# A change to a kernel

A Trainium2 kernel in raw Bass for eight cores. Each change is traced through the code before it is run; then its result is given, and at the end why.

## The inputs

From the reference program:

~~~python
kernel_name = 'mk_flamingo_gated_d1_seqx_r4_c58f4e'
~~~

The reference program's inputs, by name, type and shape, before any split over the cores:

~~~text
x: float32 [4, 1024, 256]
ctx_1024: float32 [4, 77, 256]
mask_BxS2_ff1: float32 [4, 77]
g_xattn: float32 [1]
g_ffn: float32 [1]
L0_xattn_wq: float32 [256, 256]
L0_xattn_wk: float32 [256, 256]
L0_xattn_wv: float32 [256, 256]
L0_xattn_ln_gamma: float32 [256]
L0_xattn_ln_beta: float32 [256]
L0_xattn_dense_w: float32 [256, 256]
L0_xattn_dense_b: float32 [256]
L0_ffn_wqkv: float32 [2, 256, 1536]
L0_ffn_q_scale: float32 [2, 64]
L0_ffn_k_scale: float32 [2, 64]
L0_ffn_wo: float32 [2, 512, 256]
L0_ffn_ln_g: float32 [2, 256]
L0_ffn_ln_b: float32 [2, 256]
L0_ffn_w1: float32 [2, 256, 1364]
L0_ffn_b1: float32 [2, 1364]
L0_ffn_w2: float32 [2, 682, 256]
L0_ffn_b2: float32 [2, 256]
~~~

## The kernel

This version passes the check below. Parts that the changes do not touch are left out, as marked.

~~~python
from contextlib import ExitStack
import numpy as np
import concourse.bass as bass
from concourse import mybir
from concourse.alu_op_type import AluOpType as ALU
ACT = mybir.ActivationFunctionType
AX = mybir.AxisListType
F32 = mybir.dt.float32
BF16 = mybir.dt.bfloat16
F32R = mybir.dt.float32r
P = 128
D = 256
DC = D // P
NB, S = 4, 1024
CTX = 77
LAYERS = 2
# ... lines 17 to 22 left out
H, HD = 8, 64
INNER = H * HD
# ... lines 25 to 32 left out
T = 6
# ... lines 34 to 40 left out
XG = 2
NXG = QT // XG
W1_PIECES = 4
YG = 2
NYG = T // YG
def position_tables(first_token):
    half = np.arange(0, HD, 2, dtype=np.float32)
# ... lines 48 to 53 left out
    scale = (base[None, :] ** power[:, None]).astype(np.float32)
    scale = np.concatenate([scale, scale], -1)
# ... lines 56 to 78 left out
COL_W = COL["b1"] + LAYERS * 2 * NM
def program(nc, ctx_in, x_seq, x_own, xw_in, dw, rows_in, cols_in, kv_rows_in, wqkv, wo, w1, w2,
            tables_in, masks_in, blocks_in, ident_in, out):
    ctx = ExitStack()
    with ctx:
        place = {"": -(-nc.sbuf_base // 64) * 64}
        def sb(name, shape, dt=F32, over=None, skip=0):
            words = int(np.prod(shape[1:])) * (2 if dt == BF16 else 4) // 4
            place[name] = place[over] + 4 * skip if over else place[""]
            if not over:
                place[""] += -(-words * 4 // 32) * 32
            return nc.alloc_sbuf_tensor_at(name, shape, dt, offset=place[name])
# ... lines 91 to 94 left out
        state = sb("state", [P, T, D])
        x1 = sb("x1", [P, T, D])
        ident = sb("ident", [P, P])
        identb = sb("identb", [P, P], BF16)
        rows = sb("rows", [P, ROW_W])
        cols = sb("cols", [P, COL_W])
        tanh_g = sb("tanh_g", [P, 2])
# ... lines 102 to 116 left out
        tab = sb("tab", [P, LAYERS, T, 2, 2, HD])
        mask_sb = sb("mask_sb", [P, 2, 2, P], BF16)
        XW = T * P + 2
        xT = sb("xT", [P, 2, DC, XW], F32R)
        probs = sb("probs", [P, 2, 4, 2 * P])
        pT = sb("pT", [P, 2, 4, 2, P])
        kH = sb("kH", [P, HP, T, P], F32R)
        spare = sb("spare", [P, HP * T * P])
        kL = sb("kL", [P, HP, T, P], F32R)
        values = sb("values", [P, T, INNER])
        sq = sb("sq", [P, 2, INNER])
        ssum = sb("ssum", [P, 2 * H])
        rn = sb("rn", [P, 2, 2 * H])
        khat = sb("khat", [P, INNER])
        rot = sb("rot", [P, 2, 2, INNER])
        qS = sb("qS", [P, 2, HP, P], F32R)
        negmax = sb("negmax", [P, 2, H])
        rowmax = sb("rowmax", [P, 2, H])
        lsum = sb("lsum", [P, 2, H])
        linv = sb("linv", [P, H])
        linv_wide = sb("linv_wide", [P, INNER], over="spare")
        oraw = sb("oraw", [P, HP, P], over="spare", skip=INNER)
# ... lines 139 to 150 left out
        hid = sb("hid", [P, NM, NMAX], over="values", skip=INNER)
        hidl = sb("hidl", [P, NM, NMAX], F32R, over="hid")
        hidh = sb("hidh", [P, NM, NMAX], F32R, over="probs")
        gel = sb("gel", [P, 2, NMAX], over="probs", skip=NM * NMAX)
        minus_half = sb("minus_half", [P, 8])
        ones = sb("ones", [P, P])
        ps = [ctx.enter_context(nc.psum_tensor(f"ps{i}", [P, 512], F32)) for i in range(8)]
# ... lines 158 to 165 stand in the diff
        cmv = sb("cmv", [CTX, 2, 2])
        cve = sb("cve", [CTX, 2])
        crs = sb("crs", [CTX, 2])
        xq = sb("xq", [P, QT, D], over="kL")
        xT_all = sb("xT_all", [P, DC, S], over="probs")
        qn = sb("qn", [P, 2 * XG, D], over="onorm")
        qTs = sb("qTs", [P, DC, QT, P], over="values")
# ... lines 173 to 177 left out
        ctx_sb = sb("ctx_sb", [CTX, D], over="kH", skip=3328)
# ... lines 179 to 183 left out
        st_of, mv_of, ve_of, rs_of, nm_of = (
# ... lines 185 to 187 left out
        d_ctx, d_xw, d_rows, d_cols, d_own, d_dense, d_blocks, d_small, d_attn_w, d_output_w, d_tab, d_ffn_w, d_out = sems(
            "d_ctx d_xw d_rows d_cols d_own d_dense d_blocks d_small d_attn_w d_output_w d_tab d_ffn_w d_out")
        d_xq = [sem(f"d_xq{k}") for k in range(NXG)]
        d_xkv = sem("d_xkv")
        d_kv_rows = sem("d_kv_rows")
        d_ident = sem("d_ident")
        d_tab1 = sem("d_tab1")
        d_shifted = [sem(f"d_shifted{t}") for t in range(T)]
        consts_set, vp_ones, column_zeroed, tanh_done, folded, tab_ready = sems(
            "consts_set vp_ones column_zeroed tanh_done folded tab_ready")
        attn_hi, attn_lo, attn_lo_pool, w1_rounded, w1_split, w2_rounded, w2_split = sems(
            "attn_hi attn_lo attn_lo_pool w1_rounded w1_split w2_rounded w2_split")
        ctxT_ps, ctxT_ready, means_set, weights_mean, wq_centred, ctx_projected, ctx_stats, ctx_moments, ctx_var, ctx_rstd, ctx_normed, ctx_features = sems(
            "ctxT_ps ctxT_ready means_set weights_mean wq_centred ctx_projected ctx_stats ctx_moments ctx_var ctx_rstd ctx_normed ctx_features")
        key_values_ps, key_values_ready = sems("key_values_ps key_values_ready")
        st_done, mv_done, ve_done, rs_done, std_inverted, normed = (
# ... lines 204 to 206 left out
        beta_added, xT_ps, xT_ready, queries_ps, xqT_ps, relu_ready, qprime_ready, attended, dense_b_set = sems(
            "beta_added xT_ps xT_ready queries_ps xqT_ps relu_ready qprime_ready attended dense_b_set")
        z_sums_ready, z_ready, att_ready, attT_ps, attT_ready, dense_done, y_centred, x1_ready, x_ready = sems(
            "z_sums_ready z_ready att_ready attT_ps attT_ready dense_done y_centred x1_ready x_ready")
        halo_normed, ones_set, x1_gated, tab1_ready = sems("halo_normed ones_set x1_gated tab1_ready")
        hT_ps, hT_ready, hTlo_ready, v_proj, k_proj, q_proj, v_ready = sems(
            "hT_ps hT_ready hTlo_ready v_proj k_proj q_proj v_ready")
        k_squared, k_summed, k_clipped, k_inverted = sems("k_squared k_summed k_clipped k_inverted")
        q_squared, q_summed, q_clipped, q_inverted = sems("q_squared q_summed q_clipped q_inverted")
# ... lines 216 to 238 left out
        def row(name, width, at=0, parts=P):
            return rows[0:parts, ROW[name] + at:ROW[name] + at + width]
        def col(name, at=0, width=1, parts=P):
            return cols[0:parts, COL[name] + at:COL[name] + at + width]
# ... lines 243 to 245 left out
            return ps[5] if t else ps[0]
        def kT_bank(t):
# ... lines 248 to 253 stand in the diff
            return ps[4 + k % 2]
        def xqT_bank(k):
# ... lines 256 to 275 left out
        def _(sp):
            x_view = x_seq.rearrange("(a i m) d -> i a m d", i=2, m=QT)
            def load_x(k):
                for i in range(2):
                    sp.dma_start(xq[i * P // 2:(i + 1) * P // 2, k * XG:(k + 1) * XG, :], x_view[i, :, k * XG:(k + 1) * XG, :])\
                      .then_inc(d_xq[k], 16)
# ... lines 282 to 298 stand in the diff
                sp.dma_start(wo_in, wo[l].rearrange("(c p) n -> p c n", p=P)).then_inc(d_output_w, 16)
            def load_ffn_weights(l):
                sp.dma_start(w1_in, w1[l].rearrange("(c p) n -> p c n", p=P)).then_inc(d_ffn_w, 16)
                sp.dma_start(w2_in[0:MC, 0:NM - 1, :], w2[l][0:MC * (NM - 1), :].rearrange("(m p) n -> p m n", p=MC))\
                  .then_inc(d_ffn_w, 16)
                sp.dma_start(w2_in[0:MW[-1], NM - 1, :], w2[l][MC * (NM - 1):HID, :]).then_inc(d_ffn_w, 16)
            def load_shifted(l, t):
                half = slice(P, D)
                sp.wait_ge(x_attn, q_before(l, t) + 1)
                if l:
                    sp.wait_ge(hn_ready, q_before(l - 1, t) + 1)
                sp.dma_start(shifted[1:P - 1, t, :], state[0:P - 2, t, half]).then_inc(d_shifted[t], 16)
# ... lines 311 to 316 stand in the diff
            sp.dma_start(tab[:, 1, :, :, :, :], tables_in).then_inc(d_tab1, 16)
            for l in range(LAYERS):
                for t in range(1, T):
                    load_shifted(l, t)
                    if t == T - 3 and l + 1 < LAYERS:
                        sp.wait_ge(q_proj, q_before(l, T - 1) + 1)
                        load_qkv_weights(l + 1)
                if l + 1 < LAYERS:
                    load_output_weights(l + 1)
                    sp.wait_ge(x_ready, T + OWN * (l + 1))
                    load_ffn_weights(l + 1)
            out_view = out.rearrange("(w p) d -> p w d", p=P)
            for t in range(1, T):
                sp.wait_ge(summed_out, t)
                sp.dma_start(out_view[:, t - 1, :], x1[:, t, :]).then_inc(d_out, 16)
            sp.wait_ge(d_out, 16 * OWN)
        @block.gpsimd
        def _(pool):
# ... lines 335 to 337 left out
            pool.memset(f32(xT[:, 1, 1, 0:1]), 0.0).then_inc(column_zeroed, 1)
            pool.memset(minus_half[:, :], -0.5).then_inc(consts_set, 1)
            pool.wait_ge(consts_set, 1)
            def inverse_std(t, k, done):
                pool.wait_ge(ve_done[t], k + 1)
                pool.tensor_tensor(rs_of[t, k][:, :], ve_of[t, k][:, :], minus_half[:, 0:NORM_TILES[t][0]], ALU.pow)\
                    .then_inc(done, 1)
            def rstd_and_shift(t, k):
                inverse_std(t, k, std_inverted[t])
# ... lines 347 to 373 stand in the diff
                pool.tensor_tensor(rn[:, t % 2, c], ssum[:, c], minus_half[:, 0:H], ALU.pow).then_inc(inverted, 1)
            def invert_k(l, t):
                invert_norms(t, kv_before(l, t), 0, k_clipped, k_inverted)
            def invert_q(l, t):
                invert_norms(t, q_before(l, t), 1, q_clipped, q_inverted)
            def rotate_keys(l, t):
# ... lines 380 to 382 left out
                src = khat[:, :].rearrange("p (h d) -> p h d", h=H)
                pool.tensor_tensor(rot[:, 1, 0, :].rearrange("p (h d) -> p h d", h=H), src,
# ... lines 385 to 387 left out
                for a in range(2):
                    ins = pool.tensor_tensor(
                        dst[:, :, 1 - a, :], src[:, :, a, :],
                        tab[:, l, t:t + 1, 1, 1, a * 32:a * 32 + 32].to_broadcast((P, H, 32)), ALU.mult)
                ins.then_inc(k_prod, 1)
            def split_w1(l, piece, pieces):
                width = DC * 2 * HID // pieces
                part = slice(piece * width, (piece + 1) * width)
# ... lines 396 to 412 left out
            def group_rstd(l, g):
                n = len(GROUPS[g])
                pool.wait_ge(ffn_var, l * NG + g + 1)
                pool.tensor_tensor(frs[:, 0:n], fve[:, 0:n], minus_half[:, 0:n], ALU.pow).then_inc(ffn_rstd, 1)
# ... lines 417 to 420 left out
            def add_b2(l, g):
                for t in GROUPS[g]:
# ... lines 423 to 425 left out
                    pool.tensor_tensor(state[:, t, :], state[:, t, :], row("b2", D, l * D), ALU.add).then_inc(b2_added, 1)
            def split_hid(l, g):
                width = len(GROUPS[g]) * P
                for m in range(NM):
                    pool.wait_ge(hid_hi, (l * NG + g) * NM + m + 1)
# ... lines 431 to 449 stand in the diff
                for t in range(1, T):
                    if t == T - 1:
                        group_rstd(l, 0)
                    if t > 1 or l:
# ... lines 454 to 463 stand in the diff
                    if t == 4:
                        split_w2(l)
# ... lines 466 to 478 left out
        def _(act):
            def copy_ctxT():
                act.wait_ge(ctxT_ps, 1)
                act.activation(ctxT[:, :, 0:CTX], ps[6][:, 0:D].rearrange("p (c t) -> p c t", c=DC)[:, :, 0:CTX],
                               ACT.Copy).then_inc(ctxT_ready, 1)
            def normalise(t, k, src, dst):
                for j in range(NORM_TILES[t][0]):
                    act.wait_ge(rs_done[t], k + 1)
                    act.activation(dst(j), src(j), ACT.Identity, bias=nm_of[t, k][:, j:j + 1],
                                   scale=rs_of[t, k][:, j:j + 1]).then_inc(normed[t], 1)
            def x_in(k):
                act.wait_ge(xT_ps, k + 1)
                act.activation(xT_all[:, :, k * XG * P:(k + 1) * XG * P], xT_bank(k)[:, :].rearrange("p (c t) -> p c t", c=DC),
                               ACT.Copy).then_inc(xT_ready, 1)
            def q_in(k):
                normalise("lnq", k, lambda j: ps[k][:, j * D:(j + 1) * D], lambda j: qn[:, k % 2 * XG + j, :])
            def q_out(k):
                act.wait_ge(xqT_ps, k + 1)
                act.wait_ge(d_cols, 16)
                for c in range(DC):
                    act.activation(qTs[:, c, k * XG:(k + 1) * XG, :],
                                   xqT_bank(k)[:, c * D:(c + 1) * D].rearrange("p (j t) -> p j t", j=XG),
                                   ACT.Relu, bias=col("q_beta", c), scale=col("q_gamma", c)).then_inc(relu_ready, 1)
            def round_attn(l):
                act.wait_ge(d_attn_w, (l + 1) * 16)
                for loaded, hi, _ in attn_parts()[0:3]:
                    act.activation(hi, loaded, ACT.Copy).then_inc(attn_hi, 1)
            def round_output(l):
                act.wait_ge(d_output_w, (l + 1) * 16)
# ... lines 508 to 527 stand in the diff
                act.wait_ge(attT_ps, n + 1)
                act.activation(attT[:, :, 4 * n:4 * n + 4, :],
                               att_bank(n)[:, :].rearrange("p (h i a) -> p i h a", h=4, i=2), ACT.Copy).then_inc(attT_ready, 1)
            def inner_input(k):
                for j in range(YG):
                    t = k * YG + j
# ... lines 534 to 547 stand in the diff
                act.wait_ge(k_summed, n)
                act.wait_ge(k_proj, n + 1)
                act.activation(sq[:, 0, :], k_bank(t)[:, :], ACT.Square).then_inc(k_squared, 1)
            def square_q(l, t):
                n = q_before(l, t)
                act.wait_ge(q_summed, n)
                act.wait_ge(q_prod, n + 1)
                act.activation(sq[:, 1, :], ps[4][:, :], ACT.Square).then_inc(q_squared, 1)
            def copy_v(l, t):
                act.wait_ge(v_proj, kv_before(l, t) + 1)
                act.activation(values[:, value_slot(l, t), :], v_bank(t)[:, :], ACT.Copy).then_inc(v_ready, 1)
            def round_q(l, t):
                act.wait_ge(qT_ps, q_before(l, t) + 1)
                act.activation(qS[:, 0, :, :], ps[4][:, :].rearrange("p (h t) -> p h t", h=HP), ACT.Copy).then_inc(q_hi, 1)
            def round_k(l, t):
                act.wait_ge(kT_ps, kv_before(l, t) + 1)
                act.activation(kH[:, :, t, :], kT_bank(t)[:, :].rearrange("p (h t) -> p h t", h=HP), ACT.Copy)\
                   .then_inc(k_hi, 1)
            def exps(l, t, a):
                n = q_before(l, t)
                act.wait_ge(pT_ps, 2 * n)
                for i in range(4):
                    h = 4 * a + 2 * (i % 2) + i // 2
                    act.wait_ge(bias_ready, 4 * n + 2 * a + i // 2 + 1)
                    act.activation(probs[:, a, i, :], ps[2 * a + i // 2][:, (i % 2) * D:(i % 2 + 1) * D], ACT.Exp,
                                   scale=rn[:, t % 2, H + h:H + h + 1], bias=negmax[:, t % 2, h:h + 1],
                                   accum_out=lsum[:, t % 2, h:h + 1]).then_inc(exped, 1)
            def copy_pT(l, t, a):
# ... lines 576 to 578 left out
                for i in range(2):
                    ins = act.activation(pT[:, a, 2 * i:2 * i + 2, :, :],
                                         ps[2 * a + i][:, :].rearrange("p (h b q) -> p h b q", h=2, b=2), ACT.Copy)
                ins.then_inc((pTA_ready, pTB_ready)[a], 1)
            def copy_o(l, t):
# ... lines 584 to 586 left out
                act.activation(oraw[:, :, :], ps[7][:, :].rearrange("p (h t) -> p h t", h=HP), ACT.Copy).then_inc(o_copied, 1)
            def step(l, t):
                if t > 1:
                    copy_o(l, t - 1)
                exps(l, t, 0)
                square_k(l, t + 1)
# ... lines 593 to 598 stand in the diff
                round_q(l, t + 1)
                round_k(l, t + 1)
                if t + 2 < T:
                    copy_v(l, t + 2)
            def copy_hnT(l, g):
                act.wait_ge(expanded, (l * NG + g) * 2 * NM)
                for c in range(DC):
                    act.wait_ge(hnT_ps, (l * NG + g) * DC + (DC if g == 0 else c + 1))
                    act.activation(hnT[:, c, 0:group_width(g)], hnT_bank(g, c), ACT.Identity,
                                   bias=col("ln", l * 2 * DC + DC + c), scale=col("ln", l * 2 * DC + c)).then_inc(hnT_ready, 1)
            def gelu(l, g, m):
                act.wait_ge(expanded, (l * NG + g) * 2 * NM + 2 * m + (2 if g == 0 else 1))
                act.wait_ge(hid_ready, (l * NG + g) * NM + (m - 1 if m else 0))
                act.activation(gel[0:MW[m], m % 2, 0:group_width(g)], hidden_bank(g, m, 0)[0:MW[m]], ACT.Gelu,
                               bias=col("b1", l * 2 * NM + NM + m, parts=MW[m])).then_inc(gelu_ready, 1)
            act.preload_act_table_set("natural_log_exp_and_others")
# ... lines 615 to 639 stand in the diff
                copy_hnT(l, 0)
                exps(l, T - 1, 0)
# ... lines 642 to 663 left out
        def _(pe):
# ... lines 665 to 670 left out
            def transposes_context():
                pe.wait_ge(d_ident, 16)
                pe.wait_ge(d_ctx, 16)
                for c in range(DC):
                    mm = pe.transpose(ps[6][:, c * P:c * P + CTX], ctx_sb[:, c * P:(c + 1) * P], ident[0:CTX, 0:CTX])
                mm.then_inc(ctxT_ps, 1)
# ... lines 677 to 686 left out
            def project_context():
                pe.wait_ge(ctxT_ready, 1)
                pe.wait_ge(d_xkv, 16)
                for c in range(DC):
                    mm = pe.matmul(ps[6][0:CTX, :], ctxT[:, c, 0:CTX], xw[:, c, D:3 * D], start=(c == 0), stop=(c == DC - 1))
                mm.then_inc(ctx_projected, 1)
            def key_values():
                pe.wait_ge(ctx_features, 2)
                for c in range(DC):
                    mm = pe.matmul(ps[6][:, c * KVC:(c + 1) * KVC], kp[:, c * P:(c + 1) * P], vp[:, c, :],
                                   start=True, stop=True)
                mm.then_inc(key_values_ps, 1)
            def queries(k):
                pe.wait_ge(wq_centred, 1)
                pe.wait_ge(xT_ready, k + 1)
                for j in range(XG):
                    for c in range(DC):
                        mm = pe.matmul(ps[k][:, j * D:(j + 1) * D], xT_all[:, c, (k * XG + j) * P:(k * XG + j + 1) * P],
                                       wq_c[:, c, :], start=(c == 0), stop=(c == DC - 1))
                mm.then_inc(queries_ps, 1)
            def transposes_q(k):
                pe.wait_ge(*((relu_ready, DC * (k - 1)) if k > 1 else (xT_ready, k + XG + 1)))
                for j in range(XG):
                    pe.wait_ge(normed["lnq"], XG * k + j + 1)
                    for c in range(DC):
                        mm = pe.transpose(xqT_bank(k)[:, c * D + j * P:c * D + (j + 1) * P],
                                          qn[:, k % 2 * XG + j, c * P:(c + 1) * P], ident[:, :])
                mm.then_inc(xqT_ps, 1)
# ... lines 715 to 730 left out
            def set_dense_b(k):
                pe.wait_ge(d_rows, 16)
                for t in range(k * YG, (k + 1) * YG):
                    pe.matmul(y_bank(t), ident[:, :], row("dense_b", D), start=(t % YG == 0), stop=False)
            def dense():
                heads = P // ROWS_OF_HEAD
                pe.wait_ge(d_dense, 16)
                for t in range(T):
                    pe.wait_ge(attT_ready, t // 2 + 1)
                    for c in range(DC):
                        mm = pe.matmul(y_bank(t),
                                       attT[:, c, t * heads:(t + 1) * heads, :].rearrange("p h a -> p (h a)"),
                                       dw_sb[:, c, :], start=False, stop=(c == DC - 1 and t % YG == YG - 1))
# ... lines 744 to 761 stand in the diff
            transposes_q(3)
            attend(1)
# ... lines 764 to 772 left out
            def transpose_h(l, t, after, count):
                pe.wait_ge(x_ready, inputs_ready(l, t))
# ... lines 775 to 781 stand in the diff
                for c in range(DC):
                    at = t * P + 1 - c
                    for n, (a, b) in enumerate(HALF_SPLIT):
                        mm = pe.matmul(bank[:, :], xT[:, a, c, at:at + P], wqkv_s[b][:, c, i * INNER:(i + 1) * INNER],
                                       start=(c == n == 0), stop=(c == DC - 1 and n == 2))
                mm.then_inc(done, 1)
# ... lines 788 to 799 left out
            def transpose_q(l, t):
                pe.wait_ge(q_prod, q_before(l, t) + 1)
                pe.wait_ge(q_squared, q_before(l, t) + 1)
                transpose_rotated(l, 0, ps[4], qT_ps)
# ... lines 804 to 909 left out
            def contract(l, g, j):
                t = GROUPS[g][j]
                for m in range(NM):
                    pe.wait_ge(hid_lo, (l * NG + g) * NM + m + 1)
                    for k, (a, b) in enumerate(HALF_SPLIT):
                        mm = pe.matmul(output_bank(t), (hidh, hidl)[a][0:MW[m], m, j * P:(j + 1) * P],
# ... lines 916 to 932 stand in the diff
                for t in range(1, T - 1):
# ... lines 934 to 991 left out
        def _(dve):
# ... lines 993 to 1023 left out
            def context_stats():
                dve.wait_ge(ctx_projected, 1)
                for i in range(2):
                    dve.bn_stats(cst[:, i, :], ps[6][0:CTX, i * D:(i + 1) * D]).then_inc(ctx_stats, 1)
                dve.wait_ge(ctx_stats, 2)
                for i in range(2):
                    dve.bn_aggr(cmv[:, i, :], cst[:, i, :]).then_inc(ctx_moments, 1)
                dve.wait_ge(ctx_moments, 2)
                dve.tensor_scalar(cve[:, :], cmv[:, :, 1], EPS6, None, ALU.add).then_inc(ctx_var, 1)
            def context_centred():
                dve.wait_ge(d_kv_rows, 16)
                for i in range(2):
                    dve.scalar_tensor_tensor(out=kvh[:, i, :], in0=ps[6][0:CTX, i * D:(i + 1) * D], scalar=cmv[:, i, 0:1],
                                             in1=kv_rows[:, 0, :], op0=ALU.subtract, op1=ALU.mult).then_inc(ctx_normed, 1)
            def context_features():
                dve.wait_ge(ctx_rstd, 1)
                dve.wait_ge(ctx_normed, 2)
                for i in range(2):
                    dve.scalar_tensor_tensor(out=kvh[:, i, :], in0=kvh[:, i, :], scalar=crs[:, i:i + 1],
                                             in1=kv_rows[:, 1, :], op0=ALU.mult, op1=ALU.add).then_inc(ctx_normed, 1)
                dve.wait_ge(d_cols, 16)
                dve.wait_ge(ctx_normed, 4)
                dve.tensor_scalar(kp[:, :], kvh[:, 0, :], 0.0, EPS6, ALU.max, ALU.add).then_inc(ctx_normed, 1)
                em = col("mask", parts=CTX)
                dve.wait_ge(vp_ones, 1)
                dve.tensor_scalar(vp[:, :, 0:P], kvh[:, 1, :].rearrange("p (c e) -> p c e", c=DC), em, None, ALU.mult)\
                   .then_inc(ctx_features, 1)
                dve.wait_ge(ctx_normed, 5)
                dve.tensor_scalar(kp[:, :], kp[:, :], em, None, ALU.mult).then_inc(ctx_features, 1)
            def mask_key_values():
                dve.wait_ge(key_values_ps, 1)
                dve.wait_ge(d_blocks, 16)
                dve.tensor_tensor(kvs[:, :, :], ps[6][:, 0:DC * KVC].rearrange("p (c n) -> p c n", c=DC),
                                  blocks[:, :, :], ALU.mult).then_inc(key_values_ready, 1)
            def add_eps(k):
                dve.wait_ge(relu_ready, DC * (k + 1))
                part = qTs[:, :, XG * k:XG * (k + 1), :]
                dve.tensor_scalar(part, part, EPS6, None, ALU.add).then_inc(qprime_ready, 1)
            def divide(k):
# ... lines 1063 to 1069 left out
                part = zinv[:, XG * k:XG * (k + 1), :]
                dve.reciprocal(part, part).then_inc(z_ready, 1)
                dve.wait_ge(z_ready, k + 1)
                for j in range(XG):
                    n = XG * k + j
                    dve.tensor_tensor(
# ... lines 1076 to 1078 left out
                        ALU.mult).then_inc(att_ready, 1)
            def y_stats(k):
                dve.wait_ge(dense_done, (k + 1) * YG)
                stats("lno", k, lambda j: y_bank(k * YG + j), EPS6)
            def centre(k):
                for j in range(YG):
                    t = k * YG + j
# ... lines 1086 to 1092 stand in the diff
                    t = k * YG + j
                    dve.scalar_tensor_tensor(out=x1[:, t, :], in0=x1[:, t, :], scalar=rs_of["lno", k][:, j:j + 1],
                                             in1=state[:, t, :], op0=ALU.mult, op1=ALU.add).then_inc(x1_ready, 1)
                dve.wait_ge(x1_ready, (k + 1) * YG)
                stats("lnf", k, lambda j: x1[:, k * YG + j, :], EPS5)
            def scale_tables():
                dve.wait_ge(d_tab, 16)
                for i in range(2):
                    scale = row("qk_scale", HD, i * HD).unsqueeze(1)
                    for a in range(2):
                        ins = dve.tensor_tensor(tab[:, 0, :, i, a, :], tab[:, 0, :, i, a, :],
                                                scale.to_broadcast((P, T, HD)), ALU.mult)
                ins.then_inc(tab_ready, 1)
# ... lines 1106 to 1138 stand in the diff
                dve.wait_ge(on_ready, n + 1)
                dve.tensor_copy(oT[:, 0, :, :], onorm[:, :, :]).then_inc(oT_ready, 1)
                dve.wait_ge(oT_ready, n + 1)
                dve.tensor_tensor(oT[:, 1, :, :], onorm[:, :, :], f32(oT[:, 0, :, :]), ALU.subtract).then_inc(oTlo_ready, 1)
            def sum_squares(l, n, half, squared, summed, clipped):
                c = slice(half * H, half * H + H)
                dve.wait_ge(squared, n + 1)
                dve.tensor_reduce(ssum[:, c], sq[:, half, :].rearrange("p (h d) -> p h d", h=H), AX.X, ALU.add)\
                   .then_inc(summed, 1)
                dve.wait_ge(summed, n + 1)
                dve.wait_ge((k_inverted, q_inverted)[half], n)
                dve.tensor_scalar(ssum[:, c], ssum[:, c], 1e-24, (1.0, 1.0 / 64.0)[half], ALU.max, ALU.mult)\
                   .then_inc(clipped, 1)
            def sum_k(l, t):
                sum_squares(l, kv_before(l, t), 0, k_squared, k_summed, k_clipped)
            def sum_q(l, t):
                sum_squares(l, q_before(l, t), 1, q_squared, q_summed, q_clipped)
            def rotate(l, t, i, src, done):
                dve.tensor_tensor(rot[:, i, 0, :].rearrange("p (h d) -> p h d", h=H), src.rearrange("p (h d) -> p h d", h=H),
                                  tab[:, l, t:t + 1, i, 0, :].to_broadcast((P, H, HD)), ALU.mult)
                dst = rot[:, i, 1, :].rearrange("p (h a e) -> p h a e", h=H, a=2)
                src = src.rearrange("p (h a e) -> p h a e", h=H, a=2)
                for a in range(2):
                    ins = dve.tensor_tensor(
                        dst[:, :, 1 - a, :], src[:, :, a, :],
                        tab[:, l, t:t + 1, i, 1, a * 32:a * 32 + 32].to_broadcast((P, H, 32)), ALU.mult)
# ... lines 1165 to 1172 stand in the diff
            def rotate_halo_keys():
                dve.wait_ge(khat_ready, 1)
                rotate(0, 0, 1, khat[:, :], k_prod)
            def normalise_keys(l, t):
                n = kv_before(l, t)
                dve.wait_ge(k_inverted, n + 1)
                dve.wait_ge(k_prod, n)
                dve.tensor_tensor(khat[:, :].rearrange("p (h d) -> p h d", h=H),
                                  k_bank(t)[:, :].rearrange("p (h d) -> p h d", h=H),
                                  rn[:, t % 2, 0:H].unsqueeze(2).to_broadcast((P, H, HD)), ALU.mult).then_inc(khat_ready, 1)
            def split_q(l, t):
                dve.wait_ge(q_hi, q_before(l, t) + 1)
                dve.tensor_tensor(qS[:, 1, :, :], ps[4][:, :].rearrange("p (h t) -> p h t", h=HP), f32(qS[:, 0, :, :]),
                                  ALU.subtract).then_inc(q_lo, 1)
# ... lines 1187 to 1226 left out
            def group_var(l, g):
# ... lines 1228 to 1232 left out
                dve.tensor_scalar(fve[:, 0:n], fmv[:, 0:n, 1], EPS5, None, ALU.add).then_inc(ffn_var, 1)
            def group_apply(l, g):
# ... lines 1235 to 1237 left out
                for j, t in enumerate(GROUPS[g]):
                    dve.tensor_scalar(hn[:, j, 0:P], state[:, t, 0:P], fmv[:, j, 0:1], frs[:, j:j + 1],
                                      ALU.subtract, ALU.mult)
                    dve.tensor_scalar(hn[:, j, P:D], shifted[:, t, :], fmv[:, j, 0:1], frs[:, j:j + 1],
                                      ALU.subtract, ALU.mult).then_inc(hn_ready, 1)
            def step(l, t):
# ... lines 1244 to 1246 left out
                row_max(l, t, 1)
                if t == T - 2:
# ... lines 1249 to 1254 stand in the diff
                rotate_queries(l, t + 1)
                if t > 1:
                    add_to_state(l, t - 1)
                sum_q(l, t + 1)
# ... lines 1259 to 1283 left out
            def add_output(l, t):
                n = q_before(l, t)
                if l + 1 < LAYERS:
                    dve.wait_ge(b2_added, n + 1)
                    dve.wait_ge(contracted, n + 1)
                    dve.tensor_tensor(state[:, t, :], output_bank(t), state[:, t, :], ALU.add).then_inc(x_ready, 1)
                else:
                    dve.wait_ge(x1_gated, t)
                    dve.wait_ge(contracted, n + 1)
                    dve.scalar_tensor_tensor(out=x1[:, t, :], in0=output_bank(t), scalar=tanh_g[:, 1:2],
                                             in1=x1[:, t, :], op0=ALU.mult, op1=ALU.add).then_inc(summed_out, 1)
            def gate_state(l, t):
                dve.wait_ge(b2_added, q_before(l, t) + 1)
                dve.scalar_tensor_tensor(out=x1[:, t, :], in0=state[:, t, :], scalar=tanh_g[:, 1:2], in1=x1[:, t, :],
                                         op0=ALU.mult, op1=ALU.add).then_inc(x1_gated, 1)
            def split_attn(l, i):
                loaded, hi, lo = attn_parts()[i]
                dve.wait_ge(attn_hi, 4 * l + i + 1)
# ... lines 1302 to 1328 stand in the diff
                    step(l, t)
                t = T - 1
# ... lines 1331 to 1382 left out
def kernel(x, ctx_1024, mask_BxS2_ff1, g_xattn, g_ffn, L0_xattn_wq, L0_xattn_wk, L0_xattn_wv, L0_xattn_ln_gamma,
# ... lines 1384 to 1403 left out
    for core in range(NCORES):
# ... lines 1405 to 1410 left out
        xw = np.concatenate([by_head(np.asarray(w)) for w in (L0_xattn_wq, L0_xattn_wk, L0_xattn_wv)], 1)
        gamma_h, beta_h = by_head(gamma), by_head(beta)
        halo = np.full((P, 1), 1.0 if second else 0.0, np.float32)
# ... lines 1414 to 1433 left out
~~~

## The check

Each version is built for the chip and then run in the instruction-level simulator with its race detector on. The run must end, and the outputs must be finite and agree with the reference within bounds. A version can fail by a data race, a semaphore race, a deadlock, NaN or inf, wrong values, a read of memory that it has not written, or a refusal by the build. The simulator fills memory that was never written with NaN and refuses most reads of bytes that still belong to an earlier tile. The race detector takes semaphore waits and drains, with what follows from them, as order. Queue order serves between TensorE's matmuls and transposes, except in the row-tile case below; on another engine it does not order a compute instruction's write after an earlier compute instruction's read, whatever the distance. It also counts as data races, when nothing orders them, two engines on one PSUM bank and 32-partition quadrant, reads included; two matmuls from different row tiles of one tiling mode into one bank and quadrant; and two Pool instructions in which different Q7 cores both read or both write the same 16 partitions, the cores being counted from each operand's start partition. A wait on an engine's compute instruction covers its earlier compute instructions. Most reads of SBUF or PSUM bytes last written under another tensor's name are refused, padding included.

## Change 1, to the kernel above

~~~diff
--- before.py
+++ after.py
@@ -158,8 +158,8 @@
         xw = sb("xw", [P, DC, 3 * D], over="kH", skip=3840)
         dw_sb = sb("dw_sb", [P, DC, D], over="kH", skip=5376)
         kv_rows = sb("kv_rows", [CTX, 2, D], over="kL", skip=QT * D)
-        gT = sb("gT", [P, D], over="sq")
-        bT = sb("bT", [P, D], over="sq", skip=D)
+        gT = sb("gT", [P, D], over="values", skip=(T - 1) * INNER)
+        bT = sb("bT", [P, D], over="values", skip=(T - 1) * INNER + D)
         blocks = sb("blocks", [P, DC, KVC], over="kL", skip=QT * D + 2 * D)
         kvs = sb("kvs", [P, DC, KVC], over="sq", skip=2 * D)
         cst = sb("cst", [CTX, 2, 6])
@@ -248,6 +248,8 @@
             return ps[5] if t else ps[2]
         def v_bank(t):
             return ps[6] if t else ps[1]
+        def hT_bank(t):
+            return ps[6] if t else ps[1]
         def linv_bank(t):
             return ps[4] if t + 1 < T else ps[5]
         def xT_bank(k):
@@ -282,17 +284,18 @@
             load_x(0)
             sp.dma_start(ident[:, :], ident_in).then_inc(d_ident, 16)
             sp.dma_start(xw[:, :, 0:D], xw_in[:, :, 0:D]).then_inc(d_xw, 16)
+            sp.dma_start(ctx_sb[:, :], ctx_in).then_inc(d_ctx, 16)
             load_x(1)
-            sp.dma_start(ctx_sb[:, :], ctx_in).then_inc(d_ctx, 16)
+            sp.dma_start(xw[:, :, D:3 * D], xw_in[:, :, D:3 * D]).then_inc(d_xkv, 16)
+            sp.dma_start(kv_rows[:, :, :], kv_rows_in.partition_broadcast(CTX)).then_inc(d_kv_rows, 16)
+            sp.dma_start(cols[:, :], cols_in).then_inc(d_cols, 16)
             load_x(2)
-            sp.dma_start(xw[:, :, D:3 * D], xw_in[:, :, D:3 * D]).then_inc(d_xkv, 16)
             load_x(3)
-            sp.dma_start(cols[:, :], cols_in).then_inc(d_cols, 16)
-            sp.dma_start(kv_rows[:, :, :], kv_rows_in.partition_broadcast(CTX)).then_inc(d_kv_rows, 16)
             sp.dma_start(blocks[:, :, :], blocks_in).then_inc(d_blocks, 16)
             sp.dma_start(rows[:, :], rows_in.partition_broadcast(P)).then_inc(d_rows, 16)
             sp.dma_start(dw_sb[:, :, :], dw.rearrange("(c p) n -> p c n", p=P)).then_inc(d_dense, 16)
-            sp.dma_start(state[:, :, :], x_own.rearrange("(w p) d -> p w d", p=P)).then_inc(d_own, 16)
+            def load_own():
+                sp.dma_start(state[:, :, :], x_own.rearrange("(w p) d -> p w d", p=P)).then_inc(d_own, 16)
             def load_qkv_weights(l):
                 sp.dma_start(wqkv_in, wqkv[l].rearrange("(c p) n -> p c n", p=P)).then_inc(d_attn_w, 16)
             def load_output_weights(l):
@@ -311,6 +314,7 @@
                 sp.dma_start(shifted[P - 1:P, t, :], state[P - 2:P - 1, t, half]).then_inc(d_shifted[t], 16)
                 sp.dma_start(shifted[0:1, t, :], state[P - 1:P, t - 1, half]).then_inc(d_shifted[t], 16)
             load_qkv_weights(0)
+            load_own()
             sp.dma_start(tab[:, 0, :, :, :, :], tables_in).then_inc(d_tab, 16)
             load_output_weights(0)
             load_ffn_weights(0)
@@ -347,27 +351,45 @@
                 pool.wait_ge(std_inverted[t], k + 1)
                 pool.tensor_tensor(nm_of[t, k][:, :], nm_of[t, k][:, :], rs_of[t, k][:, :], ALU.mult)\
                     .then_inc(rs_done[t], 1)
+            pool.wait_ge(ctx_var, 1)
+            pool.tensor_tensor(crs[:, :], cve[:, :], minus_half[0:CTX, 0:2], ALU.pow).then_inc(ctx_rstd, 1)
             rstd_and_shift("lnq", 0)
             rstd_and_shift("lnq", 1)
-            pool.wait_ge(ctx_var, 1)
-            pool.tensor_tensor(crs[:, :], cve[:, :], minus_half[0:CTX, 0:2], ALU.pow).then_inc(ctx_rstd, 1)
             rstd_and_shift("lnq", 2)
             rstd_and_shift("lnq", 3)
-            pool.wait_ge(folded, 1)
-            pool.wait_ge(d_own, 16)
-            for t in range(T):
-                pool.tensor_tensor(state[:, t, :], state[:, t, :], bT[:, :], ALU.add).then_inc(beta_added, 1)
+            def add_beta(tiles):
+                pool.wait_ge(folded, 1)
+                pool.wait_ge(d_own, 16)
+                for t in tiles:
+                    pool.tensor_tensor(state[:, t, :], state[:, t, :], bT[:, :], ALU.add).then_inc(beta_added, 1)
+            def scale_tables(l, tiles, done):
+                pool.wait_ge((d_tab, d_tab1)[l], 16)
+                pool.wait_ge(d_rows, 16)
+                for i in range(2):
+                    part = tab[:, l, tiles, i, :, :]
+                    scale = row("qk_scale", HD, (l * 2 + i) * HD).unsqueeze(1).unsqueeze(1)
+                    ins = pool.tensor_tensor(part, part, scale.to_broadcast((P, tiles.stop - tiles.start, 2, HD)), ALU.mult)
+                ins.then_inc(done, 1)
             def split_attn(l, which):
                 for i in which:
                     loaded, hi, lo = attn_parts()[i]
                     pool.wait_ge(attn_hi, 4 * l + i + 1)
                     pool.tensor_tensor(lo, loaded, f32(hi), ALU.subtract).then_inc(attn_lo_pool, 1)
-            split_attn(0, (2, 1, 0))
+            split_attn(0, (1,))
+            add_beta((0, 1))
+            split_attn(0, (0,))
             inverse_std("lno", 0, rs_done["lno"])
+            scale_tables(0, slice(0, 2), tab_ready)
+            inverse_std("lnf", 0, std_inverted["lnf"])
+            pool.wait_ge(std_inverted["lnf"], 1)
+            pool.wait_ge(d_cols, 16)
+            pool.tensor_tensor(rs_of["lnf", 0][:, 0:1], rs_of["lnf", 0][:, 0:1], col("halo"), ALU.mult).then_inc(halo_normed, 1)
+            pool.wait_ge(halo_normed, 1)
+            pool.tensor_tensor(nm_of["lnf", 0][:, :], nm_of["lnf", 0][:, :], rs_of["lnf", 0][:, :], ALU.mult)\
+                .then_inc(rs_done["lnf"], 1)
             inverse_std("lno", 1, rs_done["lno"])
-            rstd_and_shift("lnf", 0)
-            inverse_std("lno", 2, rs_done["lno"])
-            rstd_and_shift("lnf", 1)
+            add_beta((2, 3))
+            split_attn(0, (2,))
             def invert_norms(t, n, half, clipped, inverted):
                 c = slice(half * H, half * H + H)
                 pool.wait_ge(clipped, n + 1)
@@ -431,19 +453,9 @@
                     pool.tensor_tensor(hidl[0:MW[m], m, 0:width], hid[0:MW[m], m, 0:width],
                                        f32(hidh[0:MW[m], m, 0:width]), ALU.subtract).then_inc(hid_lo, 1)
             invert_k(0, 0)
-            rstd_and_shift("lnf", 2)
             invert_k(0, 1)
-            split_attn(0, (3,))
+            rstd_and_shift("lnf", 1)
             pool.wait_ge(ones_set, 1)
-            pool.wait_ge(tab_ready, 1)
-            def scale_tables(l):
-                pool.wait_ge(d_tab1, 16)
-                for i in range(2):
-                    scale = row("qk_scale", HD, (l * 2 + i) * HD).unsqueeze(1)
-                    for a in range(2):
-                        ins = pool.tensor_tensor(tab[:, l, :, i, a, :], tab[:, l, :, i, a, :],
-                                                 scale.to_broadcast((P, T, HD)), ALU.mult)
-                ins.then_inc(tab1_ready, 1)
             for l in range(LAYERS):
                 if l:
                     pool.wait_ge(tab1_ready, 1)
@@ -454,10 +466,14 @@
                         invert_k(l, t)
                     rotate_keys(l, t)
                     invert_q(l, t)
-                    if l and t == 1:
+                    if t == 1:
+                        if l == 0:
+                            scale_tables(0, slice(2, T), tab_ready)
+                            add_beta((4, 5))
+                            inverse_std("lno", 2, rs_done["lno"])
+                            rstd_and_shift("lnf", 2)
+                            scale_tables(1, slice(0, T), tab1_ready)
                         split_attn(l, (3,))
-                    if l == 0 and t == 1:
-                        scale_tables(1)
                     if t in (2, 3):
                         split_w1(l, 2 * t - 4, W1_PIECES)
                         split_w1(l, 2 * t - 3, W1_PIECES)
@@ -508,20 +524,20 @@
                 for loaded, hi, _ in attn_parts()[3:4]:
                     act.activation(hi, loaded, ACT.Copy).then_inc(attn_hi, 1)
             x_in(0)
+            copy_ctxT()
             x_in(1)
-            copy_ctxT()
+            q_in(0)
             x_in(2)
-            q_in(0)
-            x_in(3)
             q_in(1)
             q_out(0)
+            x_in(3)
             q_in(2)
             q_out(1)
+            act.wait_ge(d_rows, 16)
+            act.activation(tanh_g[:, :], row("gates", 2), ACT.Tanh).then_inc(tanh_done, 1)
             q_in(3)
             q_out(2)
             q_out(3)
-            act.wait_ge(d_rows, 16)
-            act.activation(tanh_g[:, :], row("gates", 2), ACT.Tanh).then_inc(tanh_done, 1)
             round_attn(0)
             round_output(0)
             for n in range(XHN // 4):
@@ -534,14 +550,10 @@
                     act.wait_ge(rs_done["lnf"], k + 1)
                     ins = act.activation(state[:, t, :], x1[:, t, :], ACT.Identity, bias=nm_of["lnf", k][:, j:j + 1],
                                          scale=rs_of["lnf", k][:, j:j + 1])
-                    if t == 0:
-                        ins.then_inc(halo_normed, 1)
-                        act.wait_ge(halo_normed, 1)
-                        ins = act.activation(state[:, t, :], state[:, t, :], ACT.Copy, scale=col("halo"))
                     ins.then_inc(x_ready, 1)
             def copy_hT(l, t):
                 act.wait_ge(hT_ps, kv_before(l, t) + 1)
-                act.activation(xT[:, 0, :, 1 + t * P:1 + (t + 1) * P], ps[6][:, 0:D].rearrange("p (c t) -> p c t", c=DC),
+                act.activation(xT[:, 0, :, 1 + t * P:1 + (t + 1) * P], hT_bank(t)[:, 0:D].rearrange("p (c t) -> p c t", c=DC),
                                ACT.Copy).then_inc(hT_ready, 1)
             def square_k(l, t):
                 n = kv_before(l, t)
@@ -593,6 +605,8 @@
                 exps(l, t, 1)
                 copy_pT(l, t, 0)
                 copy_pT(l, t, 1)
+                if l == 0 and t == 1:
+                    inner_input(2)
                 square_q(l, t + 1)
                 if t + 2 < T:
                     copy_hT(l, t + 2)
@@ -615,25 +629,26 @@
             inner_input(0)
             copy_hT(0, 0)
             copy_hT(0, 1)
-            act.wait_ge(y_centred, T)
             square_k(0, 0)
+            square_k(0, 1)
+            square_q(0, 1)
+            round_q(0, 1)
             inner_input(1)
+            copy_v(0, 0)
+            copy_v(0, 1)
+            round_k(0, 0)
+            copy_hT(0, 2)
+            round_k(0, 1)
+            copy_v(0, 2)
             for l in range(LAYERS):
                 if l:
                     act.preload_act_table_set("natural_log_exp_and_others")
-                square_k(l, 1)
-                if l == 0:
-                    inner_input(2)
-                    copy_v(l, 0)
-                copy_v(l, 1)
-                if l == 0:
-                    round_k(l, 0)
-                square_q(l, 1)
-                if l == 0:
-                    copy_hT(l, 2)
-                round_q(l, 1)
-                round_k(l, 1)
-                copy_v(l, 2)
+                    square_k(l, 1)
+                    copy_v(l, 1)
+                    square_q(l, 1)
+                    round_q(l, 1)
+                    round_k(l, 1)
+                    copy_v(l, 2)
                 for t in range(1, T - 1):
                     step(l, t)
                 copy_o(l, T - 2)
@@ -744,18 +759,18 @@
                     mm.then_inc(dense_done, 1)
             transposes_x(0)
             mean_of_weights()
+            transposes_context()
             transposes_x(1)
-            transposes_context()
             queries(0)
+            project_context()
+            queries(1)
             transposes_x(2)
-            queries(1)
+            transposes_q(0)
+            queries(2)
             transposes_x(3)
-            project_context()
-            queries(2)
-            transposes_q(0)
+            key_values()
+            transposes_q(1)
             queries(3)
-            transposes_q(1)
-            key_values()
             transposes_q(2)
             pe.wait_ge(key_values_ready, 1)
             attend(0)
@@ -775,7 +790,7 @@
                 if count:
                     pe.wait_ge(after, count)
                 for c in range(DC):
-                    mm = pe.transpose(ps[6][:, c * P:(c + 1) * P], state[:, t, c * P:(c + 1) * P], ident[:, :])
+                    mm = pe.transpose(hT_bank(t)[:, c * P:(c + 1) * P], state[:, t, c * P:(c + 1) * P], ident[:, :])
                 mm.then_inc(hT_ps, 1)
             def project(l, t, i, bank, done):
                 pe.wait_ge(hTlo_ready, kv_before(l, t) + 1)
@@ -916,17 +931,18 @@
                                        w2_s[b][0:MW[m], m, :], start=(m == k == 0), stop=(m == NM - 1 and k == 2))
                 mm.then_inc(contracted, 1)
             transpose_h(0, 0, None, 0)
-            transpose_h(0, 1, hTlo_ready, 1)
-            pe.wait_ge(attn_lo_pool, 3)
+            transpose_h(0, 1, None, 0)
+            pe.wait_ge(attn_lo_pool, 1)
             project_k(0, 0)
             project_k(0, 1)
-            pe.wait_ge(y_centred, T)
+            pe.wait_ge(attn_lo_pool, 2)
             project_q(0, 1)
+            pe.wait_ge(attn_lo_pool, 3)
             project_v(0, 0)
+            transpose_q(0, 1)
             project_v(0, 1)
             transpose_k(0, 0)
             transpose_h(0, 2, v_ready, kv_before(0, 1) + 1)
-            transpose_q(0, 1)
             transpose_k(0, 1)
             project_v(0, 2)
             for l in range(LAYERS):
@@ -1086,7 +1102,7 @@
                     dve.scalar_tensor_tensor(out=x1[:, t, :], in0=y_bank(t), scalar=mv_of["lno", k][:, j, 0:1], in1=gT[:, :],
                                              op0=ALU.subtract, op1=ALU.mult).then_inc(y_centred, 1)
             def residual(k):
-                dve.wait_ge(beta_added, T)
+                dve.wait_ge(beta_added, (k + 1) * YG)
                 dve.wait_ge(rs_done["lno"], k + 1)
                 dve.wait_ge(y_centred, (k + 1) * YG)
                 for j in range(YG):
@@ -1106,33 +1122,32 @@
             x_stats(0)
             centre_weights()
             x_stats(1)
+            context_stats()
             q_stats(0)
+            context_centred()
             q_stats(1)
-            context_stats()
+            context_features()
             x_stats(2)
             q_stats(2)
-            context_centred()
+            mask_key_values()
+            add_eps(0)
             x_stats(3)
-            context_features()
+            add_eps(1)
             q_stats(3)
-            add_eps(0)
-            mask_key_values()
-            add_eps(1)
+            divide(0)
             add_eps(2)
-            divide(0)
+            divide(1)
             add_eps(3)
-            divide(1)
             dve.wait_ge(tanh_done, 1)
             dve.tensor_scalar(gT[:, :], row("gamma", D), tanh_g[:, 0:1], None, ALU.mult)
             dve.tensor_scalar(bT[:, :], row("beta", D), tanh_g[:, 0:1], None, ALU.mult).then_inc(folded, 1)
             divide(2)
             divide(3)
-            scale_tables()
             def split_hT(l, t):
                 n = kv_before(l, t)
                 dve.wait_ge(hT_ready, n + 1)
                 part = slice(1 + t * P, 1 + (t + 1) * P)
-                dve.tensor_tensor(xT[:, 1, :, part], ps[6][:, 0:D].rearrange("p (c t) -> p c t", c=DC),
+                dve.tensor_tensor(xT[:, 1, :, part], hT_bank(t)[:, 0:D].rearrange("p (c t) -> p c t", c=DC),
                                   f32(xT[:, 0, :, part]), ALU.subtract).then_inc(hTlo_ready, 1)
             def split_oT(l, t):
                 n = q_before(l, t)
@@ -1165,8 +1180,7 @@
                 ins.then_inc(done, 1)
             def rotate_queries(l, t):
                 n = q_before(l, t)
-                if l:
-                    dve.wait_ge(tab1_ready, 1)
+                dve.wait_ge(*((tab1_ready, 1) if l else (tab_ready, min(t, 2))))
                 dve.wait_ge(q_proj, n + 1)
                 dve.wait_ge(qT_ps, n)
                 rotate(l, t, 0, ps[4][:, :], q_prod)
@@ -1249,6 +1263,8 @@
                     tile_stats(l, 0, (0, 1))
                     group_var(l, 0)
                 sum_k(l, t + 1)
+                if l == 0 and t == 1:
+                    residual(2)
                 if t > 1:
                     split_oT(l, t - 1)
                 normalise_keys(l, t + 1)
@@ -1302,27 +1318,26 @@
                 dve.tensor_tensor(lo, loaded, f32(hi), ALU.subtract).then_inc(attn_lo, 1)
             y_stats(0)
             centre(0)
+            residual(0)
             y_stats(1)
-            residual(0)
             centre(1)
-            y_stats(2)
             dve.wait_ge(column_zeroed, 1)
             split_hT(0, 0)
+            split_hT(0, 1)
             residual(1)
-            split_hT(0, 1)
-            centre(2)
             sum_k(0, 0)
-            residual(2)
+            sum_k(0, 1)
+            rotate_queries(0, 1)
             normalise_keys(0, 0)
-            sum_k(0, 1)
             rotate_halo_keys()
             normalise_keys(0, 1)
-            rotate_queries(0, 1)
+            sum_q(0, 1)
             split_k(0, 0)
-            sum_q(0, 1)
+            split_q(0, 1)
             split_hT(0, 2)
-            split_q(0, 1)
+            y_stats(2)
             split_k(0, 1)
+            centre(2)
             for l in range(LAYERS):
                 last = l + 1 == LAYERS
                 for t in range(1, T - 1):
~~~

### Trace

1. The hunks in order.
 - `gT`, `bT`: move from `sq` to `values`, words 2560 to 3071, which is slot 5.
 - `hT_bank`: new; `ps[1]` for t = 0, otherwise `ps[6]`.
 - SP: context loads go earlier; `load_own` follows `load_qkv_weights(0)`.
 - Pool head: `ctx_rstd` goes first; `add_beta` is split by tiles; `scale_tables` is now on Pool (`tab_ready`, `tab1_ready`); the halo factor is folded into `rs_of["lnf", 0]` with `halo_normed`; `split_attn` order becomes 1, 0, 2, with 3 at t = 1.
 - Pool loop: the lno/lnf 2 work moves to t = 1.
 - ACT: new order of x_in/q_in/q_out; halo copy removed; `inner_input(2)` inside `step(0,1)`; `act.wait_ge(y_centred, T)` removed; preamble `square_k(0, 0)`, `square_k(0, 1)` back to back.
 - PE: front-end order; `hT_bank`; waits on `attn_lo_pool` 1, 2, 3; `y_centred` wait removed.
 - DVE: front-end order; `residual` waits per group; `tab_ready` wait in `rotate_queries`; preamble `sum_k(0, 0)`, `sum_k(0, 1)` back to back; `residual(2)` inside `step(0,1)`.

2. gT/bT placement. `qTs` takes 2·8·128 = 2048 words of `values`, so slots 0 to 3 (S = 1024 gives QT = 8). `gT` begins at word 2560, so these two are disjoint. Both are written under their own names before `folded`. Last readers are `centre(2)` and `add_beta((4, 5))`. A later write to slot 5 can come from a `copy_v`; `value_slot` is left out. ACT in `step(0,1)` runs `inner_input(2)`, which waits for `rs_done["lnf"]`, and Pool raises that after `add_beta((4, 5))` and after DVE's `centre(2)`. `copy_v` calls in steps 1 to 3 follow it, so a write to slot 5 there is ordered. Closed for those.

3. Front-end cycles. `transposes_q(0)` waits `xT_ready` 3, from `x_in(2)`, whose PE transposes come before it. ACT reaches `x_in(2)` after `q_in(0)`, which needs `queries(0)` and `q_stats(0)`. DVE reaches `q_stats(0)` after `context_stats`, which needs `project_context`; that needs `copy_ctxT`, the second ACT item. Pool's first wait is `ctx_var`, from the same `context_stats`. `transposes_q(1)` waits `xT_ready` 4; ACT's `x_in(3)` follows `q_out(0)`, which needs `transposes_q(0)`, already earlier on PE. `key_values` waits `ctx_features` 2, and DVE reaches that before `mask_key_values`. No cycle appears; `attend` is left out.

4. Split weights. Pool increments `attn_lo_pool` for parts 1, 0, 2; PE waits 1 before `project_k`, 2 before `project_q`, 3 before `project_v`. The counts agree.

5. Halo. Could the halo scale use an unfinished `rs`? Pool waits `std_inverted["lnf"]` 1, then multiplies column 0 by `col("halo")`, waits `halo_normed` 1, then multiplies `nm`. Where the halo is 0, both scale and bias are 0, so tile 0 becomes 0, as the removed ACT copy produced. `rstd_and_shift("lnf", 1)` then waits 2. Closed.

6. Tables. `part` is [P, n, 2, HD] and the scale broadcasts over the two middle dims. `rotate_queries(0, 1)` waits `tab_ready` 1 and precedes `rotate_halo_keys` on DVE, so tile 0 is covered too. For Pool's later key rotations, the table writes precede Pool's own wait on `std_inverted["lnf"]`, in both halves. `rotate_queries(0, 2)` waits `tab_ready` 2, raised in Pool's t = 1 trip. Closed.

7. y banks. `y_bank` is left out. PE used to wait `y_centred` T before `project_q(0, 1)` in `ps[4]`; now `y_stats(2)` comes after `split_q(0, 1)`. Whether group 2 lives in a reused bank cannot be decided from printed lines.

8. DVE preamble, squares of the keys. Does `sum_k(0, 1)` overwrite sums still in use? `sum_squares` runs, for n: wait `squared` ≥ n+1; `dve.tensor_reduce(ssum[:, c], ...)`; wait `summed` ≥ n+1; then `dve.wait_ge((k_inverted, q_inverted)[half], n)`; then the in-place clip. Here `c = slice(half * H, half * H + H)`, so for keys it is columns 0 to 7 whatever t is. `ssum` is [P, 16] and has no second buffer per tile.
 - n = 0: reduce writes `ssum[:, 0:8]`, `k_summed` = 1, clip rewrites it, `k_clipped` = 1.
 - Pool: `invert_k(0, 0)` waits `k_clipped` ≥ 1, then `pool.tensor_tensor(rn[:, t % 2, c], ssum[:, c], ...)` reads those columns and raises `k_inverted` to 1.
 - n = 1: DVE waits `k_squared` ≥ 2, then the reduce writes `ssum[:, 0:8]`. The wait `k_inverted` ≥ 1 comes only after that write.

9. Could `k_squared` = 2 imply `k_inverted` = 1? It comes from ACT `square_k(0, 1)`, which waits `k_summed` ≥ 1 and `k_proj` ≥ 2. `k_summed` 1 is raised by the first reduce, before even the first clip. `k_proj` 2 is from PE `project_k(0, 1)`, whose printed waits are `attn_lo_pool` 1 and, in `project`, `hTlo_ready` 2; the wrapper `project_k` is left out. ACT has no wait on Pool's inversion before `square_k(0, 1)`. So nothing printed carries `k_inverted`.

10. What ordered this before? The old list was `sum_k(0, 0)`, `residual(2)`, `normalise_keys(0, 0)`, `sum_k(0, 1)`, and `normalise_keys` starts with `dve.wait_ge(k_inverted, n + 1)`, so DVE held the inversion before the second reduce. The steady `step` has the same shape: `normalise_keys(l, t + 1)` lies between successive `sum_k` calls. The new list puts `normalise_keys(0, 0)` after `sum_k(0, 1)`, so that order is lost.

11. A second look at the same pair on DVE alone: the clip for n = 0 reads and writes `ssum[:, 0:8]`, and the reduce for n = 1 writes it, with no wait on `k_clipped` between them. The Trainium skill's page on VectorE warns that DRAIN does not make a same-engine dependency safe, and the check gives queue order no force for a write after an earlier read. So the same line is unordered there too. The race is present on every schedule, since it is an absence of order. On the device Pool is also late: `split_attn(0, (2,))` stands in front of `invert_k(0, 0)`, so the sums of tile 1 could be what it reads.

12. Remaining places. `sum_k(0, 1)`'s clip waits `k_inverted` 1, and Pool's `invert_k(0, 0)` depends only on earlier items, so no hang comes from it. `sum_q(0, 1)` is the first of its half and has no predecessor. `sq[:, 0]` rewritten by `square_k(0, 1)` is guarded by `k_summed` 1.

13. Forecast. The fault on printed lines is the second key reduction writing `ssum[:, 0:8]` unordered against Pool's read in `invert_k(0, 0)`, and against the first clip. The unseen `y_bank` could add a PSUM conflict, also a data race. No deadlock or refusal was found, so a data race is expected first.

Verdict before the run: it fails with a data race (chance of passing: 6 in 100).

### Result

The version failed with a data race.

~~~text
RaceCondition: Single-core race (core 0)
WRITE(ssum_75) without proper synchronization with prior op READ(ssum_75) which is Pool instruction #34, but this WRITE is only synchronized with Pool instructions through #32.
Prior Instruction I-345 :  PL TensorTensor wait:S[k_clipped]>=1 out=[dt.float32@rn_76_set:[[32, 128], [1, 8]]] in=[dt.float32@ssum_75_set:[[16, 128], [1, 8]], dt.float32@minus_half_101_set:[[8, 128], [1, 8]]] op=AluOpType.pow  update:S[k_inverted]++1
Current Instruction I-3763 : DVE TensorReduce wait:S[k_squared]>=2 out=[dt.float32@ssum_75_set:[[16, 128], [1, 8]]] in=[dt.float32@sq_74_set:[[1024, 128], [64, 8], [1, 64]]] op=AluOpType.add axis=AxisListType.X  update:S[k_summed]++1
~~~

## Trying a fix

Step 8 found it: the reduce waiting on k_squared>=2 (I-3763) rewrites ssum[:, 0:8] against Pool #34 (I-345), with DVE ordered only through #32. Moving the shared inversion wait before the reduce orders both halves and step 11's clip, keeping the new call order.

~~~diff
--- before.py
+++ after.py
@@ -1158,9 +1158,9 @@
             def sum_squares(l, n, half, squared, summed, clipped):
                 c = slice(half * H, half * H + H)
+                dve.wait_ge((k_inverted, q_inverted)[half], n)
                 dve.wait_ge(squared, n + 1)
                 dve.tensor_reduce(ssum[:, c], sq[:, half, :].rearrange("p (h d) -> p h d", h=H), AX.X, ALU.add)\
                    .then_inc(summed, 1)
                 dve.wait_ge(summed, n + 1)
-                dve.wait_ge((k_inverted, q_inverted)[half], n)
                 dve.tensor_scalar(ssum[:, c], ssum[:, c], 1e-24, (1.0, 1.0 / 64.0)[half], ALU.max, ALU.mult)\
                    .then_inc(clipped, 1)
~~~

k_inverted 1 follows Pool's read and, through k_clipped 1, the first clip, so the second reduce is ordered after both. Pool needs only k_clipped 1 and earlier work for it, and the clip already made DVE wait there, so a new deadlock is unlikely. The remaining risk is a second fault in left-out lines, chiefly y_bank now that the y_centred wait is gone from PE. Chance of passing: 70 in 100.

The patched version passed the check.

The run confirms that the key reductions are ordered and that the moved wait adds no deadlock in the simulator; the patched version was not run on a chip. The patch cures the fault. It keeps the back-to-back `sum_k` calls. The query half gets its wait through the same helper, though no run tested that half alone. No other printed place needs mending.

## Why change 1 failed

The rule is that a single-copy buffer may be rewritten only after a wait that covers its last reader on another engine; a wait placed after the write, as in `sum_squares`, protects only the clip. It comes from the check's list of what counts as order. Before the change, the wait on `k_inverted` in `normalise_keys(0, 0)` protected these lines.

A chip could be harmed: the Trainium skill's architecture overview calls the engines independent processors ordered only through semaphores, so Pool could read tile 1's sums. Not run.

The trace in hindsight. The forecast was right, and steps 8 to 10 decided it. Step 11 adds the first clip against the second reduce on DVE, "with no wait on `k_clipped` between them". No run reports that pair; in the patched version the wait on `k_inverted`, which follows `k_clipped`, orders it. The VectorE page that step 11 cites warns of a read after a write on one engine; this pair is a write after a read and a write, so step 11 rests on the check's rule rather than on that page. One aside needs correcting: step 3 calls `ctx_var` Pool's first wait, but the printed `pool.wait_ge(consts_set, 1)` stands before it. That wait is on Pool's own memset, so the finding of no cycle is untouched. Step 7 rested on the left-out `y_bank`, and step 3 left `attend` open; step 9 also rested partly on the left-out `project_k`, which the message settles. The patched version settles the first two doubts for the check, since the repair leaves those lines alone.

To carry over. When a reorder brings two calls of a helper together, look for the cross-engine wait that the call formerly between them supplied, and check that some wait, in the helper or ahead of the call, still covers the old reader before the helper's first write to a single-copy buffer.
